# A change to a kernel

A Trainium2 kernel in raw Bass. Each change is traced through the code before it is run; then its result is given, and at the end why.

## The inputs

From the reference program:

~~~python
kernel_name = 'mk_conv_attn_hybrid_d4_conv_nhwc768_r4_2fae20'
~~~

The reference program's inputs, by name, type and shape:

~~~text
x: float32 [4, 16, 16, 192]
L0_conv_in_proj_w: float32 [192, 192]
L0_conv_conv_w: float32 [96, 1, 3, 3]
L0_conv_conv_b: float32 [96]
L0_conv_x_proj_w: float32 [4, 44, 96]
L0_conv_dt_projs_w: float32 [4, 96, 12]
L0_conv_dt_projs_b: float32 [4, 96]
L0_conv_A_logs: float32 [384, 16]
L0_conv_Ds: float32 [384]
L0_conv_out_norm_g: float32 [96]
L0_conv_out_norm_b: float32 [96]
L0_conv_out_proj_w: float32 [192, 96]
L1_conv_w_qkv: float32 [192, 576]
L1_conv_w_out: float32 [192, 192]
L2_attn_w_qkv: float32 [576, 192]
L2_attn_b_qkv: float32 [576]
L2_attn_w_proj: float32 [192, 192]
L2_attn_b_proj: float32 [192]
L2_attn_w_fc1: float32 [768, 192]
L2_attn_b_fc1: float32 [768]
L2_attn_w_fc2: float32 [192, 768]
L2_attn_b_fc2: float32 [192]
L2_attn_g1: float32 [192]
L2_attn_beta1: float32 [192]
L2_attn_g2: float32 [192]
L2_attn_beta2: float32 [192]
L2_attn_scales: float32 [13]
L2_ffn_gate_w: float32 [16, 192]
L2_ffn_w1: float32 [16, 512, 192]
L2_ffn_w2: float32 [16, 192, 512]
L2_ffn_w3: float32 [16, 512, 192]
L2_ffn_sw1: float32 [1024, 192]
L2_ffn_sw2: float32 [192, 1024]
L2_ffn_sw3: float32 [1024, 192]
L3_attn_w_qkv: float32 [192, 576]
L3_attn_b_qkv: float32 [576]
L3_attn_w_out: float32 [192, 192]
L3_attn_b_out: float32 [192]
L3_ffn_Wr: float32 [8, 192]
L3_ffn_Wi: float32 [8, 768, 192]
L3_ffn_bi: float32 [8, 768]
L3_ffn_Wo: float32 [8, 192, 768]
L3_ffn_bo: float32 [8, 192]
~~~

## The kernel

This version passes the check below. Parts that the changes do not touch are left out, as marked.

~~~python
import concourse.bass as bass
from concourse import mybir
from contextlib import ExitStack
F32 = mybir.dt.float32
BF16 = mybir.dt.bfloat16
F16 = mybir.dt.float16
I16 = mybir.dt.int16
I32 = mybir.dt.int32
U32 = mybir.dt.uint32
ALU = mybir.AluOpType
ACT = mybir.ActivationFunctionType
AX = mybir.AxisListType
ds = bass.ds
NB = 4
HW = 16
L = HW * HW
T = NB * L
C = 192
P = 128
CH = C // 2
NT = T // P
# ... lines 22 to 27 left out
    def sb(self, name, shape, dt=F32):
        return self.stack.enter_context(self.nc.sbuf_tensor(name, shape, dt))
    def ps(self, name, shape, dt=F32):
# ... lines 31 to 42 left out
        self.eng, self.sem, self.base, self.k = eng, sem, 0, 0
# ... lines 44 to 48 left out
        self.start, self.base, self.k, self.steps = self.k, self.k + i * steps, 0, steps
    def end(self, times):
        assert self.k == self.steps, (self.k, self.steps)
        self.base, self.k = 0, self.start + times * self.steps
class GroupNorm:
    N = 2 * NB
    def __init__(self, ctx, pre, buffers=None):
        s = lambda n: ctx.sem(f"{pre}_{n}")
        self.stats, self.gmean, self.spread, self.gvar = s("gn_stats"), s("gn_gmean"), s("gn_spread"), s("gn_gvar")
        self.var, self.std, self.scale, self.out = s("gn_var"), s("gn_std"), s("gn_scale"), s("gn_out")
        sb = lambda n, sh: (buffers or ctx).sb(f"{pre}_{n}", sh)
# ... lines 60 to 66 left out
    def vector(self, v, src, dst, ps, ready, order=range(2 * NB)):
# ... lines 68 to 92 left out
    def tensor(self, pe, group, ps, ready=None):
# ... lines 94 to 137 left out
CG = P // NS
NG = DI // CG
# ... lines 140 to 147 left out
def scan_layer(nc, const, X, D):
    with ExitStack() as stack:
        ctx = Ctx(nc, stack)
# ... lines 151 to 169 left out
        ps = ctx.ps("ps_l1", [P, 8, BANK])
        d_dram = nc.dram_tensor("scan_d", (KD, DI, T), F32, kind="Internal").ap()
        S = lambda n: ctx.sem(f"l1_{n}")
        loaded_xT = [S(f"loaded_xT{h}") for h in range(2)]
        loaded_g, loaded_w, loaded_p, loaded_s = S("loaded_g"), S("loaded_w"), S("loaded_p"), S("loaded_s")
        cleared, zeroed, proj, padded, tapped, convd, activated, gated = (
            S("cleared"), S("zeroed"), S("proj"), S("padded"), S("tapped"), S("convd"), S("activated"), S("gated"))
        constants, diagonal, summed, folded, folded_sb = S("constants"), S("diagonal"), S("summed"), S("folded"), S("folded_sb")
# ... lines 178 to 186 left out
        turned, stats, var, std, rstd, normed, back, gate, res_ps, res = (
            S("turned"), S("stats"), S("var"), S("std"), S("rstd"), S("normed"), S("back"), S("gate"), S("res_ps"), S("res"))
        STEPS = 2 * NG
# ... lines 190 to 204 left out
        before = inner.sb("before_f", [P, P])
# ... lines 206 to 210 left out
        def images_of_tap(n, half):
            i, j = divmod(n, 3)
            rows = pad[:, i:i + NB * (HW + 1), j:j + HW].rearrange("p (b r) w -> p b r w", r=HW + 1)
            return rows[:, 2 * half:2 * half + 2, 0:HW, :]
        with nc.Block() as block:
            @block.sync
            def _(sp_):
                for h in range(2):
                    sp_.dma_start(xT[:, h, :], D["xT"][:, h, :]).then_inc(loaded_xT[h], 16)
                sp_.dma_start(group[:, :], D["group"]).then_inc(loaded_g, 16)
                for dst, src in ((w_in, "w_in"), (cw, "cw"), (cb, "cb"), (const["ident"], "ident"), (Dk, "Dk"), (gamma, "out_g"),
                                 (beta, "out_b")):
                    sp_.dma_start(dst[:], D[src]).then_inc(loaded_w, 16)
                for dst, src in ((wdt, "wdt"), (dtw, "dtw"), (dtb, "dtb"), (Alog, "Alog")):
                    sp_.dma_start(dst[:], D[src]).then_inc(loaded_p, 16)
                for dst, src in ((wB, "wB"), (wC, "wC"), (before, "before"), (sel, "sel"), (selT, "selT"), (w_out, "w_out0")):
                    sp_.dma_start(dst[:], D[src]).then_inc(loaded_s, 16)
# ... lines 228 to 234 stand in the diff
                pool.memset(pad[:], 0.0).then_inc(cleared, 1)
                pool.memset(const["all"][:, :], 1.0).then_inc(constants, 1)
            @block.vector
            def _(v):
# ... lines 239 to 241 left out
                v.tensor_reduce(Dsum[:, :], Dk[:, :], AX.X, ALU.add).then_inc(summed, 1)
                v.tensor_copy(const["identb"][:, :], const["ident"][:, :]).then_inc(constants, 1)
                v.tensor_copy(const["identh"][:, :], const["ident"][:, :]).then_inc(constants, 1)
# ... lines 245 to 261 left out
                v.tensor_copy(const["before"][:, :], before[:, :]).then_inc(constants, 1)
            @block.scalar
            def _(act):
                gn.scalar(act)
                act.wait_ge(loaded_w, 112)
                for n in range(PTAPS):
                    at = TAPS - PTAPS + n
                    act.activation(diag[:, n, :], const["ident"][0:DI, 0:DI], ACT.Copy, scale=cw[:, at:at + 1]).then_inc(diagonal, 1)
                act.wait_ge(folded, 1)
                act.activation(W[:, :, :].rearrange("p k c -> p (k c)"), ps[0:DI, 6, 0:KD * DI], ACT.Copy).then_inc(folded_sb, 1)
                act.wait_ge(cleared, 1)
                for half in range(NHALF):
                    act.wait_ge(proj, half + 1)
                    act.activation(padded_rows[:, 2 * half:2 * half + 2, 1:1 + HW, 1:1 + HW],
                                   images(ps[0:DI, half, :]), ACT.Copy).then_inc(padded, 1)
                act.wait_ge(summed, 1)
                act.activation(diag[:, PTAPS, :], const["ident"][0:DI, 0:DI], ACT.Copy, scale=Dsum[:, 0:1]).then_inc(diagonal, 1)
                act.wait_ge(proj, 4)
                act.activation(zs[:, :], banks(2, 4, DI), ACT.Silu).then_inc(gated, 1)
                act.wait_ge(gated, 1)
                act.activation(zg[:, :], zs[:, :], ACT.Copy, scale=gamma[:, 0:1]).then_inc(gated, 1)
                act.activation(zb[:, :], zs[:, :], ACT.Copy, scale=beta[:, 0:1]).then_inc(gated, 1)
                for half in range(NHALF):
                    act.wait_ge(convd, (half + 1) * (TAPS - PTAPS + 1))
                    act.activation(xc[:, 0, half * BANK:(half + 1) * BANK].rearrange("p (b t) -> p b t", b=2),
                                   conv[:, half, :, :].rearrange("p (b r) w -> p b (r w)", b=2)[:, :, 0:L], ACT.Silu, bias=cb[:, 0:1]).then_inc(activated, 1)
            @block.tensor
# ... lines 289 to 295 stand in the diff
                pe.wait_ge(loaded_p, 64)
                for k in range(KD):
                    mm = pe.matmul(ps[0:DI, 6, k * DI:(k + 1) * DI], wdt[:, k, :], dtw[:, k, :], start=True, stop=True)
# ... lines 299 to 337 left out
        with nc.Block() as block:
            @block.sync
            def _(sync):
# ... lines 341 to 343 left out
                def spread(n):
# ... lines 345 to 349 left out
                    rows = d_dram[which(n), g * CG:(g + 1) * CG, :]
                    sync.dma_start(d_sp[:, n % NSP, :], rows.unsqueeze(0).broadcast_to([NS, CG, T])).then_inc(spread_d[n % NSP], 16)
# ... lines 352 to 568 left out
HE = 16
HG = 4
HK = 7
QT = L // P
# ... lines 573 to 576 left out
def neighbour_layer(nc, K, X, D):
    with ExitStack() as stack:
        ctx = Ctx(nc, stack)
# ... lines 580 to 599 left out
        ps = ctx.ps("ps_l2", [P, 8, BANK])
        S = lambda n: ctx.sem(f"l2_{n}")
        loaded, masked, x_turned, x_sb, cleared = S("loaded"), S("masked"), S("x_turned"), S("x_sb"), S("cleared")
        proj, high, split, v_proj, v_sb = S("proj"), S("high"), S("split"), S("v_proj"), S("v_sb")
        picked, picked_act, picked_vec = S("picked"), S("picked_act"), S("picked_vec")
        scores, peak, nm_turned, nm_sb, scored, expd, summed = (
            S("scores"), S("peak"), S("nm_turned"), S("nm_sb"), S("scored"), S("expd"), S("summed"))
        o_sb, bc, inverse, normed, o_proj, added = S("o_sb"), S("bc"), S("inverse"), S("normed"), S("o_proj"), S("added")
        QS = HE ** -0.5
# ... lines 609 to 615 left out
        with nc.Block() as block:
# ... lines 617 to 692 left out
            def _(act):
# ... lines 694 to 697 left out
                def take_high(i):
                    half, o = i // 4, ORDER[i % 4]
                    act.wait_ge(proj, i + 1)
                    act.activation(hi[:, o, half * BANK:(half + 1) * BANK], ps[0:CH, i if i < 4 else 2 + i % 2, :], ACT.Copy,
                                   scale=QS if o < 2 else 1.0).then_inc(high, 1)
# ... lines 703 to 878 left out
def quantised_layer(nc, K, X, D, ln):
    with ExitStack() as stack:
        ctx = Ctx(nc, stack)
# ... lines 882 to 888 left out
        rows = ctx.sb("q_rows", [P, 7, C])
# ... lines 890 to 914 left out
        sums = ctx.sb("q_sums", [P, NH, QT])
# ... lines 916 to 926 left out
        ps = ctx.ps("ps_l3", [P, 8, BANK])
        S = lambda n: ctx.sem(f"l3_{n}")
        loaded, w_loaded, vec, w_quantised, quantised, first_ln = (
# ... lines 930 to 932 left out
        taken, pool_past = S("taken"), S("pool_past")
        scores, shifted, clipped, negmax, diff, quot, whole, rest, expo, square, expd, factor = (
            S("scores"), S("shifted"), S("clipped"), S("negmax"), S("diff"), S("quot"), S("whole"), S("rest"),
            S("expo"), S("square"), S("expd"), S("factor"))
        prob, floored, turned, turned_sb, summed, o_sb = (
# ... lines 938 to 941 left out
        up, gelu, hq, down, down_read = S("up"), S("gelu"), S("hq"), S("down"), S("down_read")
# ... lines 943 to 945 left out
        SLOTS = NH + 2
        with nc.Block() as block:
# ... lines 948 to 1143 left out
            def _(act):
# ... lines 1145 to 1158 left out
                def shift(b, h):
                    act.wait_ge(scores, b * NH + h + 1)
                    act.wait_ge(diff, (b * NH + max(h - 1, 0)) * QT)
                    act.activation(lt[:, h % 2, :, :].rearrange("p q k -> p (q k)"), ps[:, h % 2, :], ACT.Identity,
                                   scale=kf[:, K_ATTN:K_ATTN + 1], bias=kf[:, K_MAGIC:K_MAGIC + 1]).then_inc(shifted, 1)
                def slots(b, first, second):
# ... lines 1165 to 1169 left out
                    for n in range(SLOTS):
# ... lines 1171 to 1183 left out
                        if first and h < NH:
                            act.wait_ge(diff, (b * NH + h + 1) * QT)
                            act.wait_ge(whole, b * NH + max(h - 1, 0))
                            act.activation(qv[:, h % 2, :], xi[:, h % 2, :, :].rearrange("p q k -> p (q k)"), ACT.Identity,
                                           scale=kf[:, K_INV:K_INV + 1], bias=kf[:, K_QB:K_QB + 1]).then_inc(quot, 1)
# ... lines 1189 to 1213 left out
            def _(pe):
# ... lines 1215 to 1241 left out
                def slots(b, first, second):
                    pb = b - 1
                    for n in range(SLOTS + 1):
# ... lines 1245 to 1255 left out
                        if second and 0 <= g < NH:
# ... lines 1257 to 1262 left out
                            mm.then_inc(turned, 1)
                        if second and 0 <= e < NH:
                            pe.wait_ge(turned_sb, pb * NH + e + 1)
                            if e == 0:
                                pe.wait_ge(o_sb, pb)
# ... lines 1268 to 1271 left out
                            mm.then_inc(summed, 1)
# ... lines 1273 to 1276 left out
                pe.wait_ge(o_sb, NB)
# ... lines 1278 to 1309 left out
class Turned:
    def __init__(self, ctx):
        self.turned, self.copied = ctx.sem("uT_turned"), ctx.sem("uT_copied")
    def tensor(self, pe, use, ln, ln_use, U, ps, ident):
        for n in range(4):
# ... lines 1315 to 1318 left out
            mm.then_inc(self.turned, 1)
    def scalar(self, act, use, uT, ps):
        for n in range(4):
            act.wait_ge(self.turned, 4 * use + n + 1)
            act.activation(uT[:, n % 2, (n // 2) * BANK:(n // 2 + 1) * BANK], ps[0:CH, n, :], ACT.Copy).then_inc(self.copied, 1)
    def wait(self, eng, use):
        eng.wait_ge(self.copied, 4 * (use + 1))
CA = P
CB = C - CA
# ... lines 1328 to 1334 stand in the diff
class Block:
    def __init__(self, kind, arg, wset):
        self.kind, self.arg, self.wset = kind, arg, wset
def expert_layer(nc, K, X, D, ln, pre, use, routed, tiles, gated, out=None):
    WU = 2 if gated else 1
    NU = WU * tiles * P
    ND = tiles * C
    PAIRS = tiles // 2
# ... lines 1343 to 1345 left out
    plan = []
# ... lines 1347 to 1351 left out
    ROUTED = routed + OVER
# ... lines 1353 to 1357 left out
    STEPS = len(plan)
    def source(w):
        if gated and w in (0, sets - 1):
            return routed + (w > 0), None
        n = w - (1 if gated else 0)
        return (n, None) if n < routed else (None, n - routed)
    begins = [min(b for b in range(STEPS) if plan[b].wset == w) for w in range(sets)]
    ends = [max(b for b in range(STEPS) if plan[b].wset == w) for w in range(sets)]
    NST = 4
    with ExitStack() as stack:
# ... lines 1368 to 1373 stand in the diff
        ga = ctx.sb(f"{pre}_ga", [CA, 2, routed], F16)
        gb = ctx.sb(f"{pre}_gb", [2 * CB, 2, routed], F16)
        iota = ctx.sb(f"{pre}_iota", [P, routed])
# ... lines 1377 to 1382 left out
        wts = ctx.sb(f"{pre}_wts", [P, NT, 2])
# ... lines 1384 to 1400 left out
        wa_hi = [ctx.sb(f"{pre}_wa_hi{a}", [CA, NU], F16) for a in range(2)]
        wa_lo = [ctx.sb(f"{pre}_wa_lo{a}", [CA, NU], F16) for a in range(2)]
        wb_hi = [ctx.sb(f"{pre}_wb_hi{a}", [2 * CB, NU], F16) for a in range(2)]
        wb_lo = [ctx.sb(f"{pre}_wb_lo{a}", [2 * CB, NU], F16) for a in range(2)]
# ... lines 1405 to 1418 stand in the diff
        half_bank = lambda n: ps[:, n, 0:PARTS_X * P].bitcast(F16)
        S = lambda n: ctx.sem(f"{pre}_{n}")
# ... lines 1421 to 1427 stand in the diff
        picked, ranked, placed, scattered = S("picked"), S("ranked"), S("placed"), S("scattered")
        comb_turned, comb_sb, bias_ps, bias_added = S("comb_turned"), S("comb_sb"), S("bias_ps"), S("bias_added")
        hi_ab, hi_d, lo_ab, lo_d = S("hi_ab"), S("hi_d"), S("lo_ab"), S("lo_d")
        turned, turned_sb, up, activated, h_full, h_high, h_done, down, taken, added = (
            S("turned"), S("turned_sb"), S("up"), S("activated"), S("h_full"), S("h_high"), S("h_done"), S("down"),
# ... lines 1433 to 1438 stand in the diff
        with nc.Block() as block:
            @block.sync
            def _(sync):
                def load(w):
# ... lines 1443 to 1447 left out
                    if late is None:
                        rows = lambda n: slice(expert * n, (expert + 1) * n)
                    else:
# ... lines 1451 to 1453 left out
                        rows = lambda n: ds(pick_up * n, n)
                    sync.dma_start(st_a[a][:, :], D[f"{pre}_ua"][rows(CA), :]).then_inc(w_in[a], 16)
                    for half in range(2):
                        sync.dma_start(st_b[a][half * CB:(half + 1) * CB, :], D[f"{pre}_ub"][rows(CB), :]).then_inc(w_in[a], 16)
                    sync.dma_start(st_d[a][:, :], D[f"{pre}_dn"][rows(P), :]).then_inc(w_in[a], 16)
                    if not gated:
                        if w >= 4:
                            sync.wait_ge(activated, tiles * (w - 3))
                        sync.dma_start(bias[:, w % 4, :], D[f"{pre}_b"][rows(P), :]).then_inc(b_in[w % 4], 16)
# ... lines 1463 to 1472 stand in the diff
                                   o_sb[:, n % 2, :, :]).then_inc(stored[n % 2], 16)
                for dst, src in ((ga_f, f"{pre}_ga"), (gb_f, f"{pre}_gb"), (iota, "iota"), (first, "first")):
# ... lines 1475 to 1480 stand in the diff
                for b in range(-2, STEPS + 2):
                    while ahead < sets and begins[ahead - NST] <= b - 1:
                        load(ahead)
# ... lines 1484 to 1496 stand in the diff
                    b, q = divmod(k, PAIRS)
                    if gated:
                        pool.wait_ge(h_full, k + 1)
# ... lines 1500 to 1503 left out
                    src = h32[:, k % 3, :] if gated else act_out[:, k % 3, :]
                    pool.tensor_copy(h_hi[:, b % 2, q, :], src).then_inc(h_high, 1)
                def scatter(n):
                    j, t = divmod(n, NT)
                    if n == 0:
# ... lines 1509 to 1518 stand in the diff
                            pool.wait_ge(stored[n], 16 * ((ROUTED + 1 - n) // 2))
                    pool.indirect_dma_start(out=got[:, t, j, :], out_offset=None, in_=K["scratch_y"][:, :],
                                            in_offset=bass.IndirectOffsetOnAxis(ap=slot[:, j * NT + t:j * NT + t + 1], axis=0)
                                            ).then_inc(gathered[t], 16)
                moved = 0
                back = 0
                for k in range(STEPS * PAIRS):
                    while moved < 2 * NT and (not gated or (k >= 2 and moved < 4 + 3 * (k - 2))):
                        scatter(moved)
                        moved += 1
                    while gated and k >= (STEPS - 1) * PAIRS and back < 3 * (k + 1 - (STEPS - 1) * PAIRS):
# ... lines 1530 to 1536 stand in the diff
            def _(v):
                step = Chain(v, route)
                ln.vector(v, use, X, U, 1e-5)
                for n in range(2):
                    at = slice(n * NT // 2, (n + 1) * NT // 2)
                    v.wait_ge(row_hi, 2 * n + 1)
                    v.scalar_tensor_tensor(U16[:, at, CA:2 * CA], U[:, at, 0:CA], XS, U16[:, at, 0:CA], ALU.mult, ALU.subtract).then_inc(row_lo, 1)
                    v.wait_ge(row_hi, 2 * n + 2)
                    v.scalar_tensor_tensor(U16[:, at, C + CA:2 * C], U[:, at, CA:C], XS, U16[:, at, 2 * CA:C + CA], ALU.mult, ALU.subtract).then_inc(row_lo, 1)
                v.wait_ge(gate_hi, 2)
                v.scalar_tensor_tensor(ga[:, 1, :], ga_f[:, :], WS, ga[:, 0, :], ALU.mult, ALU.subtract).then_inc(gate_sb, 1)
                v.scalar_tensor_tensor(gb[:, 1, :], gb_f[:, :], WS, gb[:, 0, :], ALU.mult, ALU.subtract).then_inc(gate_sb, 1)
# ... lines 1549 to 1551 left out
                def split_up(w):
                    a = w % 2
                    v.wait_ge(hi_ab, 2 * w + 1)
                    v.scalar_tensor_tensor(wa_lo[a][:, :], st_a[w % NST][:, :], WS, wa_hi[a][:, :], ALU.mult, ALU.subtract).then_inc(lo_ab, 1)
                    v.wait_ge(hi_ab, 2 * w + 2)
                    v.scalar_tensor_tensor(wb_lo[a][:, :], st_b[w % NST][:, :], WS, wb_hi[a][:, :], ALU.mult, ALU.subtract).then_inc(lo_ab, 1)
                def split_down(w):
                    a = w % 2
                    v.wait_ge(hi_d, w + 1)
                    v.scalar_tensor_tensor(wd_lo[a][:, :], st_d[w % NST][:, :], WS, wd_hi[a][:, :], ALU.mult, ALU.subtract).then_inc(lo_d, 1)
# ... lines 1562 to 1572 left out
                def take_shared(b):
# ... lines 1574 to 1578 left out
                    v.scalar_tensor_tensor(X[:, 2 * q:2 * q + 2, :], ps[:, 6 + b % 2, :].rearrange("p (i c) -> p i c", i=2)[:, :, 0:C],
                                           1 / WS, X[:, 2 * q:2 * q + 2, :], ALU.mult, ALU.add).then_inc(added, 1)
# ... lines 1581 to 1594 left out
                for t in range(NT):
                    v.max(best[:, t, :], lg[:, t, :]).then_inc(top, 1)
                for t in range(NT):
                    v.wait_ge(top, t + 1)
# ... lines 1599 to 1605 stand in the diff
                v.tensor_tensor(both[:], pick[:, 0, :, :], pick[:, 1, :, :], ALU.add).then_inc(picked, 1)
                step(v.memset(ones16[:, :], 1.0))
                if gated:
                    step(v.tensor_copy(wts[:], best[:, :, 0:2]))
                else:
                    step(v.tensor_tensor(wts[:, :, 1], best[:, :, 1], best[:, :, 0], ALU.subtract))
                    v.wait_ge(route_act, 1)
# ... lines 1613 to 1618 stand in the diff
                rank = ps[:, 7, 0:NR].rearrange("p (t e) -> p t e", t=NT)
                v.wait_ge(ranked, 1)
                step(v.tensor_scalar(more[:, :], ps[:, 5, 0:routed], 1.0, 1 / BS, ALU.max, ALU.mult))
                step(v.tensor_scalar(more[:, :], more[:, :], -1 / BS - 0.5 + 0.5 / BS, MAGIC, ALU.add, ALU.add))
# ... lines 1623 to 1639 left out
                if not gated:
# ... lines 1641 to 1647 left out
                    for q in range(NT // 2):
                        v.wait_ge(bias_ps, q + 1)
                        v.tensor_tensor(X[:, 2 * q:2 * q + 2, :], X[:, 2 * q:2 * q + 2, :],
                                        ps[:, 4 + q, 0:2 * C].rearrange("p (a c) -> p a c", a=2), ALU.add).then_inc(bias_added, 1)
                for b in range(STEPS):
                    w = plan[b].wset
                    k = b * PAIRS
                    if b >= 1:
                        low(k - 1)
                    if ends[w] == b and w + 1 < sets:
                        split_up(w + 1)
                    if gated and b >= 1:
# ... lines 1660 to 1665 stand in the diff
                            gate(k + q)
                    if b >= 1 and plan[b - 1].kind == "shared":
                        take_shared(b - 1)
                low(STEPS * PAIRS - 1)
# ... lines 1670 to 1688 stand in the diff
                    a = w % 2
                    act.wait_ge(w_in[w % NST], 16 * WD * (w // NST + 1))
                    if w >= 2:
                        act.wait_ge(up, PAIRS * (ends[w - 2] + 1))
                    act.activation(wa_hi[a][:, :], st_a[w % NST][:, :], ACT.Copy, scale=WS).then_inc(hi_ab, 1)
                    act.activation(wb_hi[a][:, :], st_b[w % NST][:, :], ACT.Copy, scale=WS).then_inc(hi_ab, 1)
                def split_down(w):
                    a = w % 2
                    act.wait_ge(w_in[w % NST], 16 * WD * (w // NST + 1))
                    if w >= 2:
# ... lines 1699 to 1705 stand in the diff
                    at = slice(n * NT // 2, (n + 1) * NT // 2)
                    ln.done(act, use, (n + 1) * NT // 2 - 1)
                    act.activation(U16[:, at, 0:CA], U[:, at, 0:CA], ACT.Copy, scale=XS).then_inc(row_hi, 1)
                    act.activation(U16[:, at, 2 * CA:C + CA], U[:, at, CA:C], ACT.Copy, scale=XS).then_inc(row_hi, 1)
                for q in (0, 2):
                    act.wait_ge(dense_turned, q + 1)
                    act.activation(xd[:, q, :, :].rearrange("p a t -> p (a t)"), half_bank(q), ACT.Copy).then_inc(dense_sb, 1)
                split_up(0)
                if gated:
                    act.wait_ge(route, 2)
                    act.activation(lg[:], lg[:], ACT.Exp, scale=UNIT).then_inc(route_act, 1)
                else:
                    act.wait_ge(route, 6)
                    act.activation(wts[:, :, 1], wts[:, :, 1], ACT.Exp).then_inc(route_act, 1)
                def turn_rows(b):
                    n = plan[b].arg
                    act.wait_ge(turned, n + 1)
                    if b >= 2:
                        act.wait_ge(up, PAIRS * (b - 1))
                    act.activation(xt[n % 2][:, :, :].rearrange("p a t -> p (a t)"), half_bank(4 + n % 2), ACT.Copy).then_inc(turned_sb, 1)
# ... lines 1726 to 1731 stand in the diff
                                   scale=1 / WS).then_inc(taken, 1)
                if plan[0].kind == "routed":
                    turn_rows(0)
                for b in range(STEPS):
                    w = plan[b].wset
                    if ends[w] == b and w + 1 < sets:
                        split_up(w + 1)
                    for q in range(PAIRS):
# ... lines 1740 to 1743 left out
                        if gated:
                            act.activation(act_out[:, k % 3, :], ps[:, 2 * (k % 2), :], ACT.Silu, scale=UNIT).then_inc(activated, 1)
# ... lines 1746 to 1759 left out
            def _(pe):
# ... lines 1761 to 1770 left out
                for t in range(NT):
                    out = ps[:, 6, t * routed:(t + 1) * routed]
                    rows = lambda part: xd[:, t // 2, part, (t % 2) * P:(t % 2 + 1) * P]
                    pe.matmul(out, rows(0), ga[:, 0, :], start=True, stop=False)
                    pe.matmul(out, rows(0), ga[:, 1, :], start=False, stop=False)
                    pe.matmul(out, rows(1), ga[:, 0, :], start=False, stop=False)
                    pe.matmul(out, rows(1), ga[:, 1, :], start=False, stop=False)
                    pe.matmul(out, rows(2), gb[:, 0, :], start=False, stop=False)
                    mm = pe.matmul(out, rows(2), gb[:, 1, :], start=False, stop=True)
# ... lines 1780 to 1792 stand in the diff
                    a = w % 2
                    if begins[w] == b:
                        pe.wait_ge(lo_ab, 2 * w + 2)
                    if plan[b].kind == "routed":
                        pe.wait_ge(turned_sb, plan[b].arg + 1)
                        x = xt[plan[b].arg % 2]
# ... lines 1799 to 1816 left out
                def down_block(b):
                    w = plan[b].wset
                    a = w % 2
                    pe.wait_ge(lo_d, w + 1)
# ... lines 1821 to 1827 stand in the diff
                        out = ps[:, 6 + b % 2, i * BS:i * BS + C]
                        for f in range(tiles):
                            tok, col = slice((f % 2) * BS + i * P, (f % 2) * BS + (i + 1) * P), slice(f * C, (f + 1) * C)
                            pe.matmul(out, h_hi[:, b % 2, f // 2, tok], wd_hi[a][:, col], start=(f == 0), stop=False)
                            pe.matmul(out, h_hi[:, b % 2, f // 2, tok], wd_lo[a][:, col], start=False, stop=False)
                            mm = pe.matmul(out, h_lo[:, b % 2, f // 2, tok], wd_hi[a][:, col], start=False, stop=(f == tiles - 1))
# ... lines 1834 to 1848 left out
                if not gated:
# ... lines 1850 to 1861 left out
                    pe.wait_ge(bias_added, NT // 2)
# ... lines 1863 to 1874 left out
def attention_layer(nc, K, X, D, ln, tr, use):
    with ExitStack() as stack:
        ctx = Ctx(nc, stack)
# ... lines 1878 to 1883 left out
        rows = ctx.sb("a_rows", [P, 2, C])
# ... lines 1885 to 1887 left out
        sums = ctx.sb("a_sums", [P, NT])
# ... lines 1889 to 1893 left out
        ps = ctx.ps("ps_l5", [P, 8, BANK])
        S = lambda n: ctx.sem(f"l5_{n}")
        loaded, biased, proj, evac, vals, v_sb = S("loaded"), S("biased"), S("proj"), S("evac"), S("vals"), S("v_sb")
        scores, peak, expd, norm, normed, turned, turned_sb, out_ps, out_sb, res_ps, res = (
            S("scores"), S("peak"), S("expd"), S("norm"), S("normed"), S("turned"), S("turned_sb"), S("out_ps"), S("out_sb"),
            S("res_ps"), S("res"))
        with nc.Block() as block:
            @block.sync
            def _(sync):
                for dst, src in ((wqk, "a_wqk"), (wv, "a_wv"), (wo, "a_wo"), (bqk, "a_bqk")):
                    sync.dma_start(dst[:], D[src]).then_inc(loaded, 16)
# ... lines 1905 to 1943 left out
            def _(act):
# ... lines 1945 to 1947 left out
                for o in range(4):
                    for half in range(NHALF):
                        n = 2 * o + half
                        act.wait_ge(proj, n + 1)
                        act.activation(qk[:, o, half * BANK:(half + 1) * BANK], ps[0:CH, n % 4, :], ACT.Identity,
                                       scale=C ** -0.5 if o < 2 else 1.0, bias=bqk[:, o:o + 1]).then_inc(evac, 1)
                for n in range(NB + 2):
                    if n < NB:
# ... lines 1956 to 1959 left out
                        for q in range(QT):
                            act.activation(Pr[:, b % 2, q, :], ps[:, b % 2, q * L:(q + 1) * L], ACT.Exp,
                                           bias=nm[:, 2 * b + q:2 * b + q + 1],
                                           accum_out=sums[:, 2 * b + q:2 * b + q + 1]).then_inc(expd, 1)
                    if n >= 2:
# ... lines 1965 to 1968 left out
                        act.activation(OT[:, b % 2, :, :], ps[0:CH, 4 + b % 2, :].rearrange("p (c t) -> p c t", c=2),
                                       ACT.Copy).then_inc(out_sb, 1)
            @block.tensor
            def _(pe):
                tr.tensor(pe, use - 4, ln, use, U, ps, K["ident"])
                tr.wait(pe, use - 4)
                pe.wait_ge(loaded, 80)
# ... lines 1976 to 1992 left out
                for n in range(NB + 3):
# ... lines 1994 to 2002 left out
                    if 1 <= n <= NB:
# ... lines 2004 to 2011 left out
                        mm.then_inc(turned, 1)
# ... lines 2013 to 2033 left out
def program(nc, D, out):
    with ExitStack() as stack:
        ctx = Ctx(nc, stack)
# ... lines 2037 to 2043 stand in the diff
        if LAYERS > 1:
            neighbour_layer(nc, K, X, D)
        ln = LayerNorm(ctx)
        tr = Turned(ctx)
# ... lines 2048 to 2055 left out
def _layouts(i):
# ... lines 2057 to 2086 left out
    head, part, e = row // (3 * HE), row // HE % 3, row % HE
# ... lines 2088 to 2145 left out
    ch = np.arange(CH)
    p = np.arange(P)
    f = lambda a: con(a.astype(np.float32))
    o["group"] = f((ch[:, None] // 6 == ch[None, :] // 6) / np.float32(6))
    o["selT"] = f((ch[:, None, None] == CG * np.arange(NG)[None, :, None] + p[None, None, :] % CG).transpose(2, 1, 0))
# ... lines 2151 to 2156 stand in the diff
    i, j = np.divmod(np.arange(T) % L, HW)
    one = np.arange(HW)
    o["n_qmask"] = con((32768.0 * np.concatenate([one[:, None] == i[None, :], one[:, None] == j[None, :]])).astype(np.float16))
    o["n_kmask"] = con(np.where(np.concatenate([near[:, i], near[:, j]]), 0.0, -65504.0).astype(np.float16))
    return o
def kernel(**inputs):
# ... lines 2163 to 2167 left out
    D = {n: nc.dram_tensor(f"in_{n}", a.shape, mybir.dt.from_np(a.dtype), kind="ExternalInput").ap()
# ... lines 2169 to 2173 left out
~~~

## The check

Each version is built for the chip and then run in the instruction-level simulator with its race detector on. The run must end, and the outputs must be finite and agree with the reference within bounds. A version can fail by a data race, a semaphore race, a deadlock, NaN or inf, wrong values, a read of memory that it has not written, or a refusal by the build. The simulator fills memory that was never written with NaN and refuses most reads of bytes that still belong to an earlier tile.

## Change 1, to the kernel above

~~~diff
--- before.py
+++ after.py
@@ -228,7 +228,7 @@
                 sp_.dma_start(X[:, :, :], D["x"].rearrange("(t p) c -> p t c", p=P)).then_inc(loaded_s, 16)
                 sp_.wait_ge(zeroed, 1)
                 sp_.dma_start(const["scratch_x"].rearrange("(p n) c -> p n c", p=P),
-                              const["zero"][:, :].unsqueeze(1).broadcast_to([P, SLOTS // P, XW])).then_inc(const["scratch_clear"], 16)
+                              const["zero"][:, :].bitcast(I32).unsqueeze(1).broadcast_to([P, SLOTS // P, XW // 2])).then_inc(const["scratch_clear"], 16)
             @block.gpsimd
             def _(pool):
                 pool.memset(const["zero"][:, :], 0.0).then_inc(zeroed, 1)
@@ -289,7 +289,7 @@
             def _(pe):
                 def idle(count):
                     for _ in range(count):
-                        pe.matmul(ps[:, 5, 0:XW], const["zero"][:, 0:P], const["zero"][:, :], start=True, stop=True)
+                        pe.matmul(ps[:, 5, 0:XT], const["zero"][:, 0:P], const["zero"][:, 0:XT], start=True, stop=True)
                 pe.wait_ge(zeroed, 1)
                 idle(20)
                 gn.tensor(pe, group, ps[0:CH, 7, :], ready=lambda e: e.wait_ge(loaded_g, 16))
@@ -1328,7 +1328,8 @@
 XS = 16.0
 WS = 256.0
 BS = 2 * P
-XW = 3 * P
+XT = 3 * P
+XW = XT + 8
 PARTS_X = 3
 OVER = (2 * T - 2) // BS
 SLOTS = (16 + OVER) * BS
@@ -1368,6 +1369,9 @@
         ctx = Ctx(nc, stack)
         U = ctx.sb(f"{pre}_U", [P, NT, C])
         U16 = ctx.sb(f"{pre}_U16", [P, NT, XW], F16)
+        U16b = U16 if gated else ctx.sb(f"{pre}_U16b", [P, NT, XW], F16)
+        tok = None if gated else ctx.sb(f"{pre}_tok", [P, 1 + NT])
+        to_row = None if gated else ctx.sb(f"{pre}_to_row", [P, ROUTED, 2], I32)
         xd = ctx.sb(f"{pre}_xd", [P, 4, PARTS_X, BS], F16)
         ga_f = ctx.sb(f"{pre}_ga_f", [CA, routed])
         gb_f = ctx.sb(f"{pre}_gb_f", [2 * CB, routed])
@@ -1405,14 +1409,15 @@
         wd_hi = [ctx.sb(f"{pre}_wd_hi{a}", [P, ND], F16) for a in range(2)]
         wd_lo = [ctx.sb(f"{pre}_wd_lo{a}", [P, ND], F16) for a in range(2)]
         bias = ctx.sb(f"{pre}_bias", [P, 4, tiles])
-        xg = [ctx.sb(f"{pre}_xg{a}", [P, 2, XW], F16) for a in range(3)]
+        NX = 3 if gated else 5
+        xg = [ctx.sb(f"{pre}_xg{a}", [P, 2, XW], F16) for a in range(NX)]
         xt = [ctx.sb(f"{pre}_xt{a}", [P, PARTS_X, BS], F16) for a in range(2)]
         act_out = ctx.sb(f"{pre}_act", [P, 3, BANK])
         h32 = ctx.sb(f"{pre}_h32", [P, 3, BANK])
         h_hi = ctx.sb(f"{pre}_h_hi", [P, 2, PAIRS, BANK], F16)
         h_lo = ctx.sb(f"{pre}_h_lo", [P, 2, PAIRS, BANK], F16)
         o_sb = ctx.sb(f"{pre}_o", [P, 2, 2, C])
-        got = ctx.sb(f"{pre}_got", [P, NT, 2, C])
+        got = ctx.sb(f"{pre}_got", [P, NT, 2, C]) if gated else None
         bo = ctx.sb(f"{pre}_bo", [routed, C])
         combT = ctx.sb(f"{pre}_combT", [routed, T])
         ps = ctx.ps(f"ps_{pre}", [P, 8, BANK])
@@ -1421,7 +1426,7 @@
         loaded, gate_hi, gate_sb = S("loaded"), S("gate_hi"), S("gate_sb")
         w_in = [S(f"w_in{a}") for a in range(NST)]
         b_in = [S(f"b_in{a}") for a in range(4)]
-        x_in = [S(f"x_in{a}") for a in range(3)]
+        x_in = [S(f"x_in{a}") for a in range(NX)]
         stored = [S(f"stored{a}") for a in range(2)]
         row_hi, row_lo, dense_turned, dense_sb = S("row_hi"), S("row_lo"), S("dense_turned"), S("dense_sb")
         logits, route, route_act, top = S("logits"), S("route"), S("route_act"), S("top")
@@ -1433,6 +1438,9 @@
             S("taken"), S("added"))
         gathered = [S(f"gathered{t}") for t in range(NT)]
         combined, out_done = S("combined"), S("out_done")
+        base, summed, tail, copied = S("base"), S("summed"), S("tail"), S("copied")
+        rowed = S("rowed")
+        LOADS = 64 if gated else 96
         WD = 4
         shared_before = lambda b: sum(p.kind == "shared" for p in plan[:b])
         routed_before = lambda b: sum(p.kind == "routed" for p in plan[:b])
@@ -1463,10 +1471,13 @@
                 def load_rows(n):
                     if n == 0:
                         sync.wait_ge(scattered, 16 * 2 * NT)
-                    if n >= 3:
-                        sync.wait_ge(turned, n - 2)
-                    sync.dma_start(xg[n % 3][:, :, :], K["scratch_x"][n * BS:(n + 1) * BS, :].rearrange("(i p) c -> p i c", p=P)
-                                   ).then_inc(x_in[n % 3], 16)
+                    if n >= NX:
+                        if gated:
+                            sync.wait_ge(turned, n - NX + 1)
+                        else:
+                            sync.wait_ge(summed, 32 * (n - NX + 1))
+                    sync.dma_start(xg[n % NX][:, :, :].bitcast(I32), K["scratch_x"][n * BS:(n + 1) * BS, :].rearrange("(i p) c -> p i c", p=P)
+                                   ).then_inc(x_in[n % NX], 16)
                 def store(n):
                     sync.wait_ge(taken, n + 1)
                     sync.dma_start(K["scratch_y"][n * BS:(n + 1) * BS, :].rearrange("(i p) c -> p i c", p=P),
@@ -1475,6 +1486,7 @@
                     sync.dma_start(dst[:], D[src][:, 0:dst.shape[1]]).then_inc(loaded, 16)
                 if not gated:
                     sync.dma_start(bo[:, :], D[f"{pre}_bo"]).then_inc(loaded, 16)
+                    sync.dma_start(tok[:, :], D["tok"][:, :]).then_inc(loaded, 16)
                 for w in range(NST):
                     load(w)
                 ahead = NST
@@ -1484,13 +1496,20 @@
                         ahead += 1
                     if 0 <= b + 2 < STEPS and plan[b + 2].kind == "routed":
                         load_rows(plan[b + 2].arg)
-                    if 0 <= b - 2 < STEPS and plan[b - 2].kind == "routed":
+                    if b == -1 and not gated:
+                        sync.dma_start(K["sums"][0:P, :], K["zero"][:, 0:2 * C].bitcast(F32)).then_inc(base, 16)
+                        sync.wait_ge(bias_added, NT // 2)
+                        sync.dma_start(K["sums"][P:P + T, :].rearrange("(t p) c -> p t c", p=P), X[:, :, :]).then_inc(base, 16)
+                    if gated and 0 <= b - 2 < STEPS and plan[b - 2].kind == "routed":
                         store(plan[b - 2].arg)
                 if out is not None:
-                    for t in range(NT):
-                        sync.wait_ge(combined, min(2 * t + 3, 2 * NT))
-                        sync.dma_start(out[t * P:(t + 1) * P, :], X[:, t, :]).then_inc(out_done, 16)
-                    sync.wait_ge(out_done, 16 * NT)
+                    sync.wait_ge(summed, 32 * ROUTED)
+                    for n in range(4):
+                        rows = slice(n * T // 4, (n + 1) * T // 4)
+                        sync.dma_start(out[rows, :].rearrange("(p a) c -> p (a c)", p=P),
+                                       K["sums"][P + n * T // 4:P + (n + 1) * T // 4, :].rearrange("(p a) c -> p (a c)", p=P)
+                                       ).then_inc(out_done, 16)
+                    sync.wait_ge(out_done, 64)
             @block.gpsimd
             def _(pool):
                 def high(k):
@@ -1509,10 +1528,27 @@
                         pool.wait_ge(K["scratch_clear"], 16)
                         pool.wait_ge(row_lo, 4)
                         pool.wait_ge(row_hi, 4)
+                        if gated:
+                            pool.memset(U16[:, :, XT:XW], 0.0).then_inc(tail, 1)
+                            pool.wait_ge(tail, 1)
+                        else:
+                            pool.tensor_copy(U16b[:, :, 0:XT], U16[:, :, 0:XT]).then_inc(copied, 1)
+                            pool.wait_ge(copied, 1)
                         pool.wait_ge(placed, 1)
                     pool.indirect_dma_start(out=K["scratch_x"][:, :],
                                             out_offset=bass.IndirectOffsetOnAxis(ap=slot[:, n:n + 1], axis=0),
-                                            in_=U16[:, t, :], in_offset=None).then_inc(scattered, 16)
+                                            in_=(U16b if j else U16)[:, t, :].bitcast(I32), in_offset=None).then_inc(scattered, 16)
+                def add_rows(n):
+                    pool.wait_ge(taken, 2 * n + 2)
+                    pool.wait_ge(rowed, n + 1)
+                    if n == 0:
+                        pool.wait_ge(base, 32)
+                    else:
+                        pool.wait_ge(summed, 32 * n)
+                    for i in range(2):
+                        pool.indirect_dma_start(out=K["sums"][:, :],
+                                                out_offset=bass.IndirectOffsetOnAxis(ap=to_row[:, n, i:i + 1], axis=0),
+                                                in_=o_sb[:, n % 2, i, :], in_offset=None, compute_op=ALU.add).then_inc(summed, 16)
                 def gather(t, j):
                     if t == 0 and j == 0:
                         for n in range(2):
@@ -1530,7 +1566,12 @@
                         gather(back // 2, back % 2)
                         back += 1
                     high(k)
-                while back < 2 * NT:
+                    if not gated and k % PAIRS == 0 and k >= 2 * PAIRS:
+                        add_rows(k // PAIRS - 2)
+                if not gated:
+                    add_rows(ROUTED - 2)
+                    add_rows(ROUTED - 1)
+                while gated and back < 2 * NT:
                     gather(back // 2, back % 2)
                     back += 1
             @block.vector
@@ -1599,7 +1640,7 @@
                     v.max_index(besti[:, t, :], best[:, t, :], lg[:, t, :]).then_inc(top, 1)
                 v.wait_ge(top, 2 * NT)
                 step(v.tensor_copy(bestf[:], besti[:]))
-                v.wait_ge(loaded, 64 if gated else 80)
+                v.wait_ge(loaded, LOADS)
                 grid = iota[:, :].unsqueeze(1).broadcast_to([P, NT, routed])
                 for j in range(2):
                     step(v.tensor_tensor(pick[:, j, :, :], grid, bestf[:, :, j:j + 1].broadcast_to([P, NT, routed]), ALU.is_equal))
@@ -1613,6 +1654,10 @@
                     step(v.tensor_scalar(wts[:, :, 0], wts[:, :, 1], 1.0, None, ALU.add))
                     step(v.reciprocal(wts[:, :, 0], wts[:, :, 0]))
                     step(v.tensor_tensor(wts[:, :, 1], wts[:, :, 1], wts[:, :, 0], ALU.mult))
+                    for j, rows in enumerate((U16, U16b)):
+                        step(v.tensor_copy(rows[:, :, XT:XT + 2].bitcast(F32), tok[:, 1:1 + NT].unsqueeze(2)))
+                        step(v.tensor_scalar(rows[:, :, XT + 2:XT + 4].bitcast(F32), wts[:, :, j:j + 1], 1 / WS, None, ALU.mult))
+                        step(v.memset(rows[:, :, XT + 4:XW], 0.0))
                 if gated:
                     gate(0)
                     gate(1)
@@ -1660,6 +1705,9 @@
                         gate(k)
                     if begins[w] == b:
                         split_down(w)
+                    if not gated:
+                        v.wait_ge(x_in[b % NX], 16 * (b // NX + 1))
+                        v.tensor_scalar(to_row[:, b, :].unsqueeze(2), xg[b % NX][:, :, XT:XT + 2].bitcast(F32), tok[:, 0:1], None, ALU.max).then_inc(rowed, 1)
                     for q in range(1, PAIRS):
                         low(k + q - 1)
                         if gated and b >= 1:
@@ -1670,19 +1718,18 @@
                 if plan[STEPS - 1].kind == "shared":
                     take_shared(STEPS - 1)
                     v.wait_ge(added, shared_before(STEPS))
-                if not gated:
-                    v.wait_ge(bias_added, NT // 2)
-                for t in range(NT):
+                for t in range(NT if gated else 0):
                     v.wait_ge(gathered[t], 32)
                     v.scalar_tensor_tensor(X[:, t, :], got[:, t, 0, :], wts[:, t, 0:1], X[:, t, :], ALU.mult, ALU.add).then_inc(combined, 1)
                     if t >= 1:
                         v.wait_ge(combined, 2 * t - 1 if t == 1 else 2 * t - 2)
                         v.scalar_tensor_tensor(X[:, t - 1, :], got[:, t - 1, 1, :], wts[:, t - 1, 1:2], X[:, t - 1, :], ALU.mult, ALU.add
                                                ).then_inc(combined, 1)
-                v.wait_ge(combined, 2 * NT - 1)
-                v.scalar_tensor_tensor(X[:, NT - 1, :], got[:, NT - 1, 1, :], wts[:, NT - 1, 1:2], X[:, NT - 1, :], ALU.mult, ALU.add
-                                       ).then_inc(combined, 1)
-                v.wait_ge(combined, 2 * NT)
+                if gated:
+                    v.wait_ge(combined, 2 * NT - 1)
+                    v.scalar_tensor_tensor(X[:, NT - 1, :], got[:, NT - 1, 1, :], wts[:, NT - 1, 1:2], X[:, NT - 1, :], ALU.mult, ALU.add
+                                           ).then_inc(combined, 1)
+                    v.wait_ge(combined, 2 * NT)
             @block.scalar
             def _(act):
                 def split_up(w):
@@ -1699,7 +1746,7 @@
                         act.wait_ge(down, ends[w - 2] + 1)
                     act.activation(wd_hi[a][:, :], st_d[w % NST][:, :], ACT.Copy, scale=WS).then_inc(hi_d, 1)
                 ln.scalar(act, use)
-                act.wait_ge(loaded, 64 if gated else 80)
+                act.wait_ge(loaded, LOADS)
                 act.activation(ga[:, 0, :], ga_f[:, :], ACT.Copy, scale=WS).then_inc(gate_hi, 1)
                 act.activation(gb[:, 0, :], gb_f[:, :], ACT.Copy, scale=WS).then_inc(gate_hi, 1)
                 for n in range(2):
@@ -1726,6 +1773,13 @@
                 def take(b):
                     n = plan[b].arg
                     act.wait_ge(down, b + 1)
+                    if not gated:
+                        if n >= 2:
+                            act.wait_ge(summed, 32 * (n - 1))
+                        for i in range(2):
+                            act.activation(o_sb[:, n % 2, i, :], ps[:, 6 + b % 2, i * BS:i * BS + C], ACT.Copy,
+                                           scale=xg[n % NX][:, i, XT + 2:XT + 4].bitcast(F32)).then_inc(taken, 1)
+                        return
                     if n >= 2:
                         act.wait_ge(stored[n % 2], 16 * (n // 2))
                     act.activation(o_sb[:, n % 2, :, :], ps[:, 6 + b % 2, :].rearrange("p (i c) -> p i c", i=2)[:, :, 0:C], ACT.Copy,
@@ -1780,13 +1834,13 @@
                 mm.then_inc(logits, 1)
                 def turn(b):
                     n = plan[b].arg
-                    pe.wait_ge(x_in[n % 3], 16 * (n // 3 + 1))
+                    pe.wait_ge(x_in[n % NX], 16 * (n // NX + 1))
                     if n >= 2:
                         pe.wait_ge(turned_sb, n - 1)
                     for part in range(PARTS_X):
                         for i in range(2):
                             mm = pe.transpose(half_bank(4 + n % 2)[:, part * BS + i * P:part * BS + (i + 1) * P],
-                                              xg[n % 3][:, i, part * P:(part + 1) * P], K["identh"][:, :])
+                                              xg[n % NX][:, i, part * P:(part + 1) * P], K["identh"][:, :])
                     mm.then_inc(turned, 1)
                 def up_block(b):
                     w = plan[b].wset
@@ -1821,7 +1875,7 @@
                     pe.wait_ge(h_done, (b + 1) * PAIRS)
                     if b >= 2:
                         if plan[b - 2].kind == "routed":
-                            pe.wait_ge(taken, plan[b - 2].arg + 1)
+                            pe.wait_ge(taken, (plan[b - 2].arg + 1) * (1 if gated else 2))
                         else:
                             pe.wait_ge(added, shared_before(b - 1))
                     for i in range(2):
@@ -2037,7 +2091,8 @@
         X = ctx.sb("X", [P, NT, C])
         K = {"ident": ctx.sb("ident", [P, P]), "identb": ctx.sb("identb", [P, P], BF16), "identh": ctx.sb("identh", [P, P], F16),
              "before": ctx.sb("before", [P, P], BF16), "all": ctx.sb("all", [P, P], BF16),
-             "scratch_x": nc.dram_tensor("scratch_x", (SLOTS, XW), F16, kind="Internal").ap(),
+             "scratch_x": nc.dram_tensor("scratch_x", (SLOTS, XW // 2), I32, kind="Internal").ap(),
+             "sums": nc.dram_tensor("sums", (P + T, C), F32, kind="Internal").ap(),
              "scratch_y": nc.dram_tensor("scratch_y", (SLOTS, C), F32, kind="Internal").ap(),
              "scratch_clear": ctx.sem("scratch_clear"), "zero": ctx.sb("zero", [P, XW], F16)}
         scan_layer(nc, K, X, D)
@@ -2151,6 +2206,7 @@
     o["sel"] = f(ch[:, None, None] == CG * np.arange(NG)[None, :, None] + p[None, None, :] % CG)
     o["ident"] = f(np.eye(P))
     o["before"] = f(p[:, None] < p[None, :])
+    o["tok"] = f(p[:, None] + P * np.arange(1 + NT)[None, :])
     o["first"] = con(np.tile(BS * np.arange(16, dtype=np.float32), (P, 1)))
     start = np.clip(np.arange(HW) - HK // 2, 0, HW - HK)
     near = (np.arange(HW)[None, :] >= start[:, None]) & (np.arange(HW)[None, :] < start[:, None] + HK)
~~~

### Trace

1. The hunks, in order.
- `scratch_clear` DMA: source bitcast to I32, width `XW // 2`.
- `idle`: width `XT`.
- Constants: `XT = 384`, `XW = 392`.
- New non-gated tiles `U16b`, `tok` [128, 9], `to_row` [128, ROUTED, 2] I32.
- `xg` and `x_in` get `NX` slots (3 gated, 5 not); `got` is gated only.
- New semaphores `base`, `summed`, `tail`, `copied`, `rowed`; `LOADS` is 64 or 96.
- `load_rows`: slot reuse waits on `summed` when not gated. `tok` is loaded.
- Sync: `sums` is seeded from `zero` and `X`; `out` is copied from `sums`.
- Pool: tail memset or copy to `U16b`; I32 scatter; `add_rows` accumulates `o_sb` into `sums`.
- Vector: writes token index and weight into columns 384 to 391; computes `to_row`; the combine is gated only.
- Scalar: `take` scales by the weight in `xg`, two increments of `taken`.
- Tensor: `NX` slots; the `taken` wait doubles.
- DRAM: `scratch_x` is I32 [SLOTS, 196], `sums` is [1152, 192]; host array `tok`.

2. Shapes and legality. `zero` is [128, 392] F16, or 196 I32, matching `scratch_x`; both sides of each copy are I32, so the SP queue casts nothing. `K["zero"][:, 0:2 * C].bitcast(F32)` is 192 floats, one `sums` row. A row is 784 bytes, so the F32 views at byte 768 and 772 start on multiples of 4. `idle` writes 384 columns, inside one bank. The accumulate is issued from GpSimd, the queue the Trainium skill ("DMA: Bandwidth & Descriptors") requires for it. The SBUF total cannot be formed from the printed lines; the non-gated layer gains 6272 + 2 × 1568 bytes plus small tiles and loses `got`, 12288 bytes.

3. `loaded`. The old non-gated count 80 is four loop loads plus `bo`; `tok` adds 16, giving 96. The vector `wait_ge(loaded, LOADS)` precedes both reads of `tok`.

4. Are the tails written before the scatter reads them? Gated: the pool memsets `U16[:, :, XT:XW]` and waits on `tail` before its first scatter; `U16b` is `U16`. Non-gated: the vector engine writes columns 384 to 391 of both tiles through `step`, and the scatter waits on `placed`, whose increment is in left-out lines. The ranking code follows the tail writes in the vector stream. The pool copy covers columns 0 to 383, disjoint from the tails, after `row_lo` and `row_hi` reach 4, and `copied` orders it before the scatter.

5. Empty slots and duplicate indices. The non-gated layer follows the gated one, so a slot that it does not fill holds either the cleared zeros or a gated row whose tail was set to 0. Such a slot gives token 0.0, and `max` with `tok[:, 0:1]` gives row p, in 0 to 127, with weight 0. Real tokens give p + 128(t + 1), in 128 to 1151, and `max` leaves them. Within one DMA (one `i`, one block) dummy rows differ by partition, and a block holds one expert's tokens, each once. The indices are unique and inside the 1152 rows.

6. `to_row`. The vector engine waits `x_in[b % 5] >= 16 * (b // 5 + 1)`: b = 0 gives slot 0 at 16, b = 5 gives slot 0 at 32, b = 22 gives slot 2 at 80. The code takes block b as routed index b; the plan is left out. `add_rows(n)` waits `rowed >= n + 1`, and each block has its own column.

7. Reuse of `xg`. Load n = 5 waits `summed >= 32`, meaning `add_rows(0)` has landed. That call waited on `taken >= 2` and `rowed >= 1`, which cover the scalar and vector reads of slot 0, and `take(0)` followed `down`, which followed the transposes of block 0 through `turned_sb`. The read of the scale in `take(n)` follows the load by the same chain from `x_in`.

8. `o_sb` and banks 6, 7. `take(2)` waits `summed >= 32` before overwriting slot 0; `take(3)` waits 64. `down_block(2)` waits `taken >= 2`, both halves of `take(0)`; `down_block(3)` waits 4. Both reuse points close.

9. Deadlock? The pool runs `add_rows(m - 2)` after `high(m * PAIRS)`. It needs `take(m - 2)`, which needs `down(m - 2)` and `add_rows(m - 4)`, all earlier. The sync load of block m waits on `add_rows(m - 5)`, reached at pool block m − 3, whose rows were loaded before. At b = −1 sync waits on `bias_added >= 4`, which comes before the vector block loop and does not need `base`. With STEPS = ROUTED the loop covers 0 to ROUTED − 3 and the two trailing calls finish the set, so `summed` reaches `32 * ROUTED`.

10. Can mixed increments meet a `summed` wait? Every wait is a multiple of 32, and pair n is issued only after `32 * n` has arrived, so each threshold has a single meaning. `base >= 32` and `out_done >= 64` are full counts.

11. The two accumulates of one `add_rows`. The wait stands before `for i in range(2)`, and nothing stands between the two `indirect_dma_start` calls. Both have `out=K["sums"][:, :]` with `compute_op=ALU.add`. Do they meet on bytes? In a block with fewer than 128 tokens plus a free slot p, partition p is empty in both halves, so both DMAs add into row p. At most 2048 of the (16 + 7) × 256 = 5888 slots are filled, if `routed` is 16, so fewer than half are filled. With more than half empty, some partition of some block is empty in both halves, whatever the routing. The Trainium skill ("DMA: Bandwidth & Descriptors") states that DMAs on one queue are not ordered and that an accumulating DMA beside another access of the same bytes needs a wait on the earlier one's semaphore. The two read-modify-writes of rows 0 to 127 are therefore unordered. The addends there are zero and `out` skips those rows, so values do not suffer, but the conflict on DRAM is real.

12. The final copy. `out` is read from `sums` after `summed >= 32 * ROUTED`. The removed `bias_added` wait is replaced by the sync wait before `X` is seeded. The weight `wts / WS` reproduces the old scaling.

13. Weighing. No build refusal, unwritten read, semaphore ambiguity or cycle shows in the printed lines. The unordered pair in step 11 exists on every schedule and is met at the first block with a partition empty in both halves, most likely `add_rows(0)`. The forecast is a data race on `sums`; it would pass only if the detector overlooks overlapping indirect accumulates.

Verdict before the run: it fails with a data race (chance of passing: 27 in 100).

### Result

The version failed with a data race.

~~~text
RaceCondition: Single-core race (core 0)
READ(sums) without proper synchronization with prior op WRITE(sums) that updates g_summed to 272, but this READ only waited on g_summed >= 256 since its last clear or decrement (4 increments before that are not counted). Both are SDMA packets (numbered per (queue, engine) ring, over the whole run, in the order their producers registered them): prior is packet #64 on SWDGE queue 0 (qPoolDynamic) engine 6; current is packet #65 on SWDGE queue 0 (qPoolDynamic) engine 6: same ring (engine 6), but no packet from #64 up to (not including) #65 carries DMB, and a bit on the later packet itself orders  [cut]
Prior Instruction I-11212 :  PL DMACopy out=[dt.float32@sums_set:[[192, 1152], [1, 192]]] in=[dt.float32@g_o_set:[[768, 128], [1, 192]], dt.int32@g_to_row_set+16:[[30, 128], [1, 1]], R[Pool_last_index_11210]] queue=qPoolDynamic mode=Copy oob_is_err=True cce_op=AluOpType.add single_packet=False ant_dge_precooked=False  update:S[g_summed]+=16
Current Instruction I-11215 :  PL DMACopy out=[dt.float32@sums_set:[[192, 1152], [1, 192]]] in=[dt.float32@g_o_set+192:[[768, 128], [1, 192]], dt.int32@g_to_row_set+17:[[30, 128], [1, 1]], R[Pool_last_index_11213]] queue=qPoolDynamic mode=Copy oob_is_err=True cce_op=AluOpType.add single_packet=False ant_dge_precooked=False  update:S[g_summed]+=16
~~~

## Trying a fix

Step 11 found this fault. Instructions I-11212 and I-11215 are the `i = 0` and `i = 1` accumulates of `add_rows(8)`: columns +16 and +17 of `to_row`. The second waited only on `summed >= 256`, while the first raises it to 272; a shared ring does not order them.

~~~diff
--- before.py
+++ after.py
@@ -1547,4 +1547,6 @@
                         pool.wait_ge(summed, 32 * n)
                     for i in range(2):
+                        if i == 1:
+                            pool.wait_ge(summed, 32 * n + 16)
                         pool.indirect_dma_start(out=K["sums"][:, :],
                                                 out_offset=bass.IndirectOffsetOnAxis(ap=to_row[:, n, i:i + 1], axis=0),
~~~

For n = 8 the second accumulate now waits for 272, the first one's full count, and for n = 0 it waits for 16. Only one accumulate is then in flight, so every count of `summed` is unambiguous and the waits on multiples of 32 keep their meaning. The added wait depends only on a DMA already issued, so it closes no cycle. A second fault in the later blocks or in the final copy remains the main risk. Chance of passing: 85 in 100.

The patched version passed the check.

The run confirms that a wait for the first accumulate's full count, `32 * n + 16`, satisfies the detector, and that no other fault lay behind it; the patched version was not run on a chip. The patch cures the fault. It gives up the overlap between the two accumulates of every `add_rows` call, blocks whose two index sets are disjoint included. No other printed accumulate needs mending.

## Why change 1 failed

The deciding rule is from the Trainium skill ("DMA: Bandwidth & Descriptors"): an accumulate reads its destination and writes it later, so another access of the same bytes must wait for its semaphore; one ring does not order a read after an earlier write. Before the change each gather filled its own part of `got`, and `combined` ordered the vector additions. On a chip the overlap could lose an addition, but only in spare rows that `out` never reads, so by the code only the checker objects (not run).

The trace in hindsight. Step 11 decided it, with the right pair and cause. Its count is false: "(16 + 7) × 256 = 5888 slots" took `routed` as 16, left out. The message's `to_row` row of 30 gives ROUTED = 15, so 3840 slots, of which 2048 are filled: "fewer than half are filled" fails. Its conclusion still holds if each expert fills its blocks in slot order, which left-out lines decide: either some block is empty, or seven blocks are full and the other eight share 256 rows, so one of them holds fewer than 128. Step 6's "b = 22" does not exist; the last block, 14, waits on slot 4 at 48. Step 13's "most likely `add_rows(0)`" did not hold: the message names `add_rows(8)`. Steps 4, 5, 6 and 9 rested on left-out lines. The result settles that the detector sees overlapping indirect accumulates.

To carry over. When a change issues accumulating scatters back to back under one wait, list the rows each can address, the spare rows for empty slots included. Unique indices within each DMA are not enough: the two sets must be disjoint, or the second DMA must be ordered after the first one's completion, as by a wait on its semaphore.
